# A change to a kernel

A Trainium2 kernel in raw Bass. Each change is traced through the code before it is run; then its result is given, and at the end why.

## The inputs

From the reference program:

~~~python
kernel_name = 'mk_xattn_ffn_d1_seqx_r4_3f722a'
~~~

The reference program's inputs, by name, type and shape:

~~~text
x: float32 [4, 512, 256]
ctx_1024: float32 [4, 512, 256]
L0_xattn_igate_kernel: float32 [768, 8]
L0_xattn_igate_bias: float32 [8]
L0_xattn_fgate_kernel: float32 [768, 8]
L0_xattn_fgate_bias: float32 [8]
L0_ffn_w_router: float32 [256, 32]
L0_ffn_w_gate: float32 [32, 256, 256]
L0_ffn_w_up: float32 [32, 256, 256]
L0_ffn_w_down: float32 [32, 256, 256]
~~~

## The kernel

This version passes the check below. Parts that the changes do not touch are left out, as marked.

~~~python
from contextlib import ExitStack
import concourse.bass as bass
from concourse import mybir
ALU = mybir.AluOpType
ACT = mybir.ActivationFunctionType
F32 = mybir.dt.float32
BF16 = mybir.dt.bfloat16
I32 = mybir.dt.int32
U32 = mybir.dt.uint32
AX_X = mybir.AxisListType.X
P = 128
NEG = -1.0e30
LN_EPS = 1e-5
NORM_EPS = 1e-6
def build(nc, x, ctx_in, ik, ib, fk, fb, w_router, w_gate, w_up, w_down, consts, out):
    B, S, D = x.shape
    NH = ik.shape[1]
    HD = D // NH
    H1 = HD + 1
    CH = S // P
    NT = B * CH
    G = D // P
    HG = P // HD
    E = w_gate.shape[0]
    T = B * S
    C = -(-5 * T // (4 * E))
    SLOTS = E * C
    ROW = D + 4
    CW = 96
    NSLOT = 11
    LAG = 5
    CHOSEN = LAG + CH + 1
    xbuf = nc.dram_tensor("xbuf", [SLOTS, ROW], F32).ap()
# ... lines 34 to 37 left out
    with ExitStack() as stack:
        def sb(name, shape, dt=F32):
            return stack.enter_context(nc.sbuf_tensor(name, shape, dt))
        def psum(name, shape, dt=F32):
            return stack.enter_context(nc.psum_tensor(name, shape, dt))
        def sem(name):
            return stack.enter_context(nc.semaphore(name))
        W = sb("W", [P, NSLOT, 3, G, D])
# ... lines 46 to 82 left out
        NC = consts.shape[1]
# ... lines 84 to 96 left out
        R = B * NH
# ... lines 98 to 102 left out
        LATE = 5
        pool_f = qkT[:].rearrange("p a t -> p (a t)")
        NR = 16
        f = [0]
        def cut(n):
            f[0] += n
            return pool_f[:, f[0] - n:f[0]]
# ... lines 110 to 124 left out
        def xtT_ps(n):
            return (pmisc if n <= NT - LAG else pq[:, n % 4])[:, 0:G * P]
        def log_ps(n):
            return (pmisc if n <= NT - LAG else pq[:, n % 4])[:, G * P:G * P + CW]
        cnt_ps = pmisc[:, 256 + CW:256 + CW + CH * E]
        x_in = [sem(f"x_in{b}") for b in range(B)]
# ... lines 131 to 157 left out
        xtT_done, xtT_ready, log_done, log_ready = sem("xtT_done"), sem("xtT_ready"), sem("log_done"), sem("log_ready")
        route_step, lexp_in, lexp_ready, hot_ready, cnt_done, slot_ready = (
            sem("route_step"), sem("lexp_in"), sem("lexp_ready"), sem("hot_ready"), sem("cnt_done"), sem("slot_ready"))
        cnt_read = sem("cnt_read")
        rows_out = sem("rows_out")
        erow_in = [sem(f"erow_in{i}") for i in range(4)]
        e_xt, e_xtT_done, e_xtT, e_base = sem("e_xt"), sem("e_xtT_done"), sem("e_xtT"), sem("e_base")
# ... lines 165 to 171 left out
        def chunk(n):
            return slice(n * P, (n + 1) * P)
        PAIRS = NT // 2 - 1
        def first(u):
            return 2 * u if u <= PAIRS else PAIRS + u
        def chunks_of(u):
            return 2 if u < PAIRS else 1
        def unit_of(n):
            return n // 2 if n < 2 * PAIRS else n - PAIRS
        def halves(u):
            return slice(first(u) % 2, first(u) % 2 + chunks_of(u))
        def rows_of(u):
            return slice(first(u), first(u) + chunks_of(u))
        def sums_of(u):
            return slice(first(u) % 4, first(u) % 4 + chunks_of(u))
        def n_state(n):
            return (n // CH) * (CH - 1) + min(n % CH + 1, CH - 1)
        @block.sync
        def _(sp):
# ... lines 191 to 210 left out
            def load_expert(e):
                s = e % NSLOT
                for m, w in enumerate((w_gate, w_up, w_down)):
                    sp.dma_start(W[:, s, m, :, :], w[e].rearrange("(p g) f -> p g f", g=G)).then_inc(w_in[s], 16)
            for e in range(NSLOT - LATE):
                load_expert(e)
            def store_base(n):
                sp.wait_ge(base_ready, n + 1)
                sp.dma_start(out_t[:, n, :], base[:, n % 2, :]).then_inc(base_out[n % 2], 16)
            def spread_queries(n):
                if n == 0:
                    sp.wait_ge(zeros_set, 2)
                    sp.wait_ge(qk_copied, NT)
                if n >= 2:
                    sp.wait_ge(scores_done, n - 1)
                for h in range(HG):
                    r = slice(h * HD, (h + 1) * HD)
                    sp.dma_start(qm[r, n % 2, :, h, :], qT[r, :, chunk(n)]).then_inc(qm_in[n % 2], 16)
# ... lines 229 to 244 left out
            def load_rows(q):
                sp.dma_start(erow[0:C, 4 * q % NR:4 * q % NR + 4, :],
                             xbuf[4 * q * C:4 * (q + 1) * C, :].rearrange("(e c) r -> c e r", c=C)
                             ).then_inc(erow_in[q % 4], 16)
            sp.wait_ge(rows_out, 16 * NT)
            for q in range(NR // 4):
                load_rows(q)
            for e in range(E):
                if e % 4 == 3 and e // 4 + NR // 4 < E // 4:
                    for i in range(4):
                        sp.wait_ge(e_stored[i], 16 * (e // 4 + 1))
                    load_rows(e // 4 + NR // 4)
                if e + NSLOT < E:
                    sp.wait_ge(e_y, e + 1)
                    load_expert(e + NSLOT)
            for i in range(4):
                sp.wait_ge(e_stored[i], 16 * (E // 4))
        @block.gpsimd
        def _(pool):
            nc.gpsimd.memset(xinit[:], 0.0).then_inc(init_set, 1)
            pool.wait_ge(init_set, 1)
            nc.gpsimd.iota(xinit[:, D + 3:D + 4].bitcast(I32), pattern=[[0, 1]], base=T,
                           channel_multiplier=0).then_inc(init_set, 1)
            nc.gpsimd.iota(rowsX[:, :, D + 3].bitcast(I32), pattern=[[P, NT]], base=0,
                           channel_multiplier=1).then_inc(idset, 1)
            nc.gpsimd.memset(wr[:], 0.0).then_inc(zeros_set, 1)
            nc.gpsimd.memset(ve[:], 1.0).then_inc(ones_set, 1)
            nc.gpsimd.memset(Wflat[0:R, NSLOT - 1, 2 * S:3 * S], 1.0).then_inc(ones_set, 1)
            nc.gpsimd.memset(qm[:], 0.0).then_inc(zeros_set, 1)
            pool.wait_ge(cst_in, 16)
            for b in range(B):
                pool.wait_ge(ln1_ready, b + 1)
                v = mv1[:, b * CH:(b + 1) * CH, 1]
                nc.gpsimd.tensor_tensor(v, v, neghalf[:, 0:CH], ALU.pow).then_inc(rstd1_ready, 1)
            def broadcast_m(n, s):
                b, c = divmod(n, CH)
                pool.wait_ge(m_in[b], 16)
                if n >= 5:
                    pool.wait_ge(own_done, n - 4)
                for signal, count in ((mb_ready, n),
                                      (r_ready, (s - 1) // 2), (rstd_ready, (s - 2) // 2)):
                    if count > 0:
                        pool.wait_ge(signal, count)
                v = decay[:, n % 5, :].rearrange("p (h i) -> p h i", i=P)
                nc.gpsimd.partition_broadcast(v, m_seq[32 * b:32 * b + 1, :, c, :], channels=P).then_inc(mb_raw, 1)
                pool.wait_ge(mb_raw, n + 1)
                nc.gpsimd.affine_select(out=v, in_=v, compare_op=ALU.is_ge, fill=NEG, base=0,
                                        pattern=[[0, NH], [1, P]], channel_multiplier=-1).then_inc(mb_ready, 1)
            pool.wait_ge(ones_set, 2)
            pool.wait_ge(zeros_set, 2)
            broadcast_m(0, 0)
            broadcast_m(1, 0)
            broadcast_m(2, 0)
            def scatter_rows(b):
                pool.wait_ge(slot_ready, b + 1)
                if b == 0:
                    pool.wait_ge(init_out, 16)
                    pool.wait_ge(idset, 1)
                for n in range(b * CH, (b + 1) * CH):
                    nc.gpsimd.indirect_dma_start(
                        out=xbuf, out_offset=bass.IndirectOffsetOnAxis(ap=slot[:, n:n + 1], axis=0),
                        in_=rowsX[:, n, :], in_offset=None, bounds_check=SLOTS - 1,
                        oob_is_err=False).then_inc(rows_out, 16)
            def head_scale(u):
                pool.wait_ge(z_ready, u + 1)
                nc.gpsimd.tensor_tensor(small[:, 4 + u % 2, halves(u)].rearrange("p c h -> p (c h)"),
                                        small[:, 2 + u % 2, halves(u)].rearrange("p c h -> p (c h)"),
                                        neghalf[:, 0:NH * chunks_of(u)], ALU.pow).then_inc(r_ready, 1)
            def row_scale(u):
                pool.wait_ge(var_ready, u + 1)
                v = rowsX[:, rows_of(u), D + 1]
                nc.gpsimd.tensor_tensor(v, v, neghalf[:, 0:chunks_of(u)], ALU.pow).then_inc(rstd_ready, 1)
            for s in range(NT):
                if s + 3 < NT:
                    broadcast_m(s + 3, s)
                elif s >= NT - 2:
                    scatter_rows(s - NT + 2)
                if s % 2 == 0 and s >= 2:
                    head_scale((s - 2) // 2)
                if s % 2 == 1 and s >= 3:
                    row_scale((s - 3) // 2)
            for u in (PAIRS, PAIRS + 1):
                head_scale(u)
            for u in (PAIRS, PAIRS + 1):
                row_scale(u)
            scatter_rows(B - 2)
            scatter_rows(B - 1)
            for e in range(E + 2):
                if e < E:
                    pool.wait_ge(e_xt, e + 1)
                    if e >= 4:
                        pool.wait_ge(e_out, e - 3)
                    nc.gpsimd.tensor_tensor(ebase[0:C, e % 4, :], erow[0:C, e % NR, 0:D], ext[0:C, e % 2, :],
                                            ALU.add).then_inc(e_base, 1)
                d = e - 2
                if d == 0:
                    for i in range(2):
                        pool.wait_ge(base_out[i], 16 * NT // 2)
                if d >= 0:
                    pool.wait_ge(e_out, d + 1)
                    nc.gpsimd.indirect_dma_start(
                        out=out_rows, out_offset=bass.IndirectOffsetOnAxis(
                            ap=erow[0:C, d % NR, D + 3:D + 4].bitcast(U32), axis=0),
                        in_=eout[0:C, d % 4, :], in_offset=None, bounds_check=T - 1,
                        oob_is_err=False).then_inc(e_stored[d % 4], 16)
        @block.scalar
        def _(act):
            for n in range(NT):
                act.wait_ge(tr1_ready, n + 1)
                nc.scalar.copy(qkT[:, :, chunk(n)],
                               pq[:, n % 4, :].rearrange("p (a t) -> p a t", t=P)).then_inc(qk_copied, 1)
            act.wait_ge(gatesT_done, 1)
            act.wait_ge(par_in2, 16 * (1 + 2 * B))
            nc.scalar.activation(logf[0:R, :], pearly[R:2 * R, :], ACT.Abs, bias=bias[R:2 * R, 0:1]).then_inc(act_gate, 1)
            act.wait_ge(act_gate, 1)
            nc.scalar.activation(logf[0:R, :], logf[0:R, :], ACT.Exp, scale=-1.0).then_inc(act_gate, 1)
            act.wait_ge(act_gate, 2)
            nc.scalar.activation(logf[0:R, :], logf[0:R, :], ACT.Ln, bias=1.0).then_inc(softplus_ready, 1)
            act.wait_ge(args_ready, 1)
            nc.scalar.activation(args[0:3 * R, :], args[0:3 * R, :], ACT.Exp).then_inc(exps_ready, 1)
            act.wait_ge(tokT_done, 1)
            nc.scalar.copy(tok[:], pstate[:].rearrange("p (c r) -> p c r", c=CH)).then_inc(tok_ready, 1)
            act.wait_ge(tok_ready, 1)
            def values(n):
                if n % CH == 0:
                    act.wait_ge(c_in[n // CH], 16)
                if n >= 4:
                    act.wait_ge(own_done, n - 3)
                    act.wait_ge(vp_ready, n_state(n - 4))
                nc.scalar.copy(ve[:, n % 4, 0:NH * H1].rearrange("p (h d) -> p h d", h=NH)[:, :, 0:HD],
                               ctxN[:, n, :].rearrange("p (h d) -> p h d", h=NH)).then_inc(ve_ready, 1)
            act.wait_ge(ones_set, 1)
            def decay_of(n):
                b, c = divmod(n, CH)
                act.wait_ge(mb_ready, n + 1)
                for h in range(NH):
                    v = decay[:, n % 5, h * P:(h + 1) * P]
                    last = nc.scalar.activation(v, v, ACT.Exp,
                                                bias=tok[:, c, 3 * R + b * NH + h:3 * R + b * NH + h + 1])
                last.then_inc(exp_done, 1)
            def squares(u):
                act.wait_ge(hs_ready, first(u) + chunks_of(u))
                if 1 <= u <= PAIRS:
                    act.wait_ge(z_ready, u)
                nc.scalar.activation(sq[:, halves(u)], hs[:, sums_of(u), :, 0:HD], ACT.Square,
                                     scale=float(HD) ** -0.5).then_inc(sq_ready, 1)
            def norm_x1(n):
                act.wait_ge(coef_ready, unit_of(n) + 1)
                if n >= 2:
                    act.wait_ge(xtT_done, n - 1)
                nc.scalar.activation(xt[:, n % 2, :], rowsX[:, n, 0:D], ACT.Identity, bias=bcoef[:, n, 1:2],
                                     scale=rowsX[:, n, D + 1:D + 2]).then_inc(xt_ready, 1)
            def copy_x1(n):
                act.wait_ge(xtT_done, n + 1)
                if n >= 2:
                    act.wait_ge(log_done, n - 1)
                nc.scalar.copy(xtT[:, n % 2], xtT_ps(n).rearrange("p (g t) -> p g t", g=G)).then_inc(xtT_ready, 1)
            def base_rows(n):
                act.wait_ge(coef_ready, unit_of(n) + 1)
                if n >= 2:
                    act.wait_ge(base_out[n % 2], 16 * (n // 2))
                nc.scalar.activation(base[:, n % 2, :], rowsX[:, n, 0:D], ACT.Identity,
                                     bias=bcoef[:, n, 1:2], scale=bcoef[:, n, 0:1]).then_inc(base_ready, 1)
            def copy_logits(n):
                act.wait_ge(log_done, n + 1)
                if n >= CH and n % CH == 0:
                    act.wait_ge(hot_ready, n // CH)
                nc.scalar.copy(logits[:, n % CH, :], log_ps(n)[:, 0:E]).then_inc(log_ready, 1)
            def exp_logits(b):
                act.wait_ge(lexp_in, b + 1)
                nc.scalar.activation(lwork[:, 1], lwork[:, 0], ACT.Exp).then_inc(lexp_ready, 1)
            values(0)
            values(1)
            decay_of(0)
            for s in range(NT):
                if s + 1 < NT:
                    decay_of(s + 1)
                if s + 2 < NT:
                    values(s + 2)
                if s >= LAG:
                    norm_x1(s - LAG)
                if s >= LAG + 1:
                    copy_logits(s - LAG - 1)
                if s >= CHOSEN and (s - CHOSEN) % CH == 0:
                    exp_logits((s - CHOSEN) // CH)
                if s >= LAG:
                    copy_x1(s - LAG)
                if s % 2 == 0 and s >= 2:
                    squares((s - 2) // 2)
                if s == NT - 1:
                    squares(PAIRS)
                if s >= LAG:
                    base_rows(s - LAG)
            n = NT - LAG
            norm_x1(n)
            copy_logits(n - 1)
            copy_x1(n)
            squares(PAIRS + 1)
            copy_logits(n)
            norm_x1(n + 1)
            norm_x1(n + 2)
            copy_x1(n + 1)
            copy_x1(n + 2)
            norm_x1(n + 3)
            norm_x1(n + 4)
            copy_x1(n + 3)
            exp_logits(B - 2)
            copy_logits(n + 1)
            copy_logits(n + 2)
            copy_logits(n + 3)
            copy_x1(n + 4)
            copy_logits(n + 4)
            base_rows(n)
            base_rows(n + 1)
            exp_logits(B - 1)
            for i in range(2, LAG):
                base_rows(n + i)
            for e in range(E):
                act.wait_ge(e_gu, e + 1)
                if e >= 2:
                    act.wait_ge(e_h, e - 1)
                nc.scalar.activation(esil[:, e % 2],
                                     pq[:, e % 2, 0:G * CW].rearrange("p (g c) -> p g c", g=G)[:, :, 0:C],
                                     ACT.Silu).then_inc(e_sil, 1)
        @block.tensor
        def _(pe):
            def gates(n):
                pe.wait_ge(qk_copied, n + 1)
                for i in range(2 * G):
                    last = nc.tensor.matmul(pown[:, n * 2 * NH:n * 2 * NH + CW], qkT[:, i, chunk(n)], wg[:, i, :],
                                            start=(i == 0), stop=(i == 2 * G - 1))
                last.then_inc(gates_done, 1)
            pe.wait_ge(cst_in, 16)
            for n in range(NT):
                if n % CH == 0:
                    pe.wait_ge(c_in[n // CH], 16)
                pe.wait_ge(xn_ready, n + 1)
                if n >= 4:
                    pe.wait_ge(qk_copied, n - 3)
                for i in range(2 * G):
                    src = xn[:, n % 4, i * P:(i + 1) * P] if i < G else ctxN[:, n, (i - G) * P:(i - G + 1) * P]
                    last = nc.tensor.transpose(pq[:, n % 4, i * P:(i + 1) * P], src, ident)
                last.then_inc(tr1_ready, 1)
                if n == 1:
                    pe.wait_ge(wg_ready, 3)
                if n >= 1:
                    gates(n - 1)
            gates(NT - 1)
            pe.wait_ge(gates_copied, 1)
            for c in range(CH):
                last = nc.tensor.transpose(pearly[0:2 * R, chunk(c)], gsb[:, c * 2 * R:(c + 1) * 2 * R], ident)
            last.then_inc(gatesT_done, 1)
            def scores(n):
                pe.wait_ge(qm_in[n % 2], 16 * HG * (n // 2 + 1))
                if n >= 2:
                    pe.wait_ge(c_ready, n - 1)
                for g in range(G):
                    last = nc.tensor.matmul(pq[:, 2 * (n % 2) + g, :], kT[:, g, chunk(n)],
                                            qm[:, n % 2, g].rearrange("p h i -> p (h i)"), start=True, stop=True)
                last.then_inc(scores_done, 1)
            scores(0)
            scores(1)
            pe.wait_ge(exps_ready, 1)
            pe.wait_ge(args_ready, 2)
            for c in range(CH):
                last = nc.tensor.transpose(pstate[:, chunk(c)], args[:, chunk(c)], ident)
            last.then_inc(tokT_done, 1)
            pe.wait_ge(chsel_ready, 1)
            nc.tensor.matmul(pmisc[:, 0:2 * B * G], headrow[R:2 * R, :], gsb[R:2 * R, 0:2 * B * G],
                             start=True, stop=True).then_inc(chdec_done, 1)
            def outputs(n):
                c = n % CH
                if c > 0:
                    pe.wait_ge(state_ready, n_state(n - 1))
                    if n_state(n - 1) > 1:
                        pe.wait_ge(carried_ready, n_state(n - 1) - 1)
                    for g in range(G):
                        w = HG * H1
                        last = nc.tensor.matmul(early[:, g * w:(g + 1) * w], qT[:, g, chunk(n)],
                                                state[:, n_state(n - 1) % 2, g, :], start=True, stop=True)
                    last.then_inc(early_done, 1)
                pe.wait_ge(c_ready, n + 1)
                pe.wait_ge(ve_ready, n + 1)
                if n == 0:
                    pe.wait_ge(gates_copied, 1)
                else:
                    pe.wait_ge(hs_ready, n)
                for h in range(NH):
                    last = nc.tensor.matmul(pown[:, h * H1:h * H1 + CW], decay[:, n % 5, h * P:(h + 1) * P],
                                            ve[:, n % 4, h * H1:h * H1 + CW], start=True, stop=True)
                last.then_inc(own_done, 1)
            def state_sum(n):
                k = n_state(n)
                pe.wait_ge(vp_ready, k)
                if k > 1:
                    pe.wait_ge(fresh_ready, k - 1)
                else:
                    pe.wait_ge(tok_ready, 1)
                w = HG * H1
                for g in range(G):
                    last = nc.tensor.matmul(pstate[:, g * w:(g + 1) * w], ctxN[:, n, g * P:(g + 1) * P],
                                            vp[:, k % 2, g * HG:(g + 1) * HG, :].rearrange("p h d -> p (h d)"),
                                            start=True, stop=True)
                last.then_inc(state_done, 1)
            def router(n):
                pe.wait_ge(xtT_ready, n + 1)
                if n == 0:
                    pe.wait_ge(par_in2, 16 * (1 + 2 * B))
                for g in range(G):
                    last = nc.tensor.matmul(log_ps(n), xtT[:, n % 2, g, :], wr[:, g, :], start=(g == 0),
                                            stop=(g == G - 1))
                last.then_inc(log_done, 1)
            def counts(b):
                pe.wait_ge(hot_ready, b + 1)
                for t in range(CH):
                    o_ = cnt_ps[:, t * E:(t + 1) * E]
                    nc.tensor.matmul(o_, ones, hotsum[:], start=True, stop=False)
                    for u in range(t):
                        nc.tensor.matmul(o_, ones, hot[:, b, u, :], start=False, stop=False)
                    last = nc.tensor.matmul(o_, tri, hot[:, b, t, :], start=False, stop=True)
                last.then_inc(cnt_done, 1)
            def transpose_x1(n):
                pe.wait_ge(xt_ready, n + 1)
                if n == 0:
                    pe.wait_ge(chdec_ready, 1)
                for g in range(G):
                    last = nc.tensor.transpose(xtT_ps(n)[:, g * P:(g + 1) * P], xt[:, n % 2, g * P:(g + 1) * P], ident)
                last.then_inc(xtT_done, 1)
            for s in range(NT):
                if s >= 2:
                    scores(s)
                if s % CH < CH - 1:
                    state_sum(s)
                if s >= LAG + 1:
                    if s > CHOSEN:
                        pe.wait_ge(cnt_read, (s - CHOSEN - 1) // CH + 1)
                    router(s - LAG - 1)
                if s >= 1:
                    outputs(s - 1)
                if s >= LAG:
                    if s > LAG:
                        pe.wait_ge(log_ready, s - LAG)
                    transpose_x1(s - LAG)
                if s >= CHOSEN and (s - CHOSEN) % CH == 0:
                    pe.wait_ge(xtT_ready, s - LAG + 1)
                    counts((s - CHOSEN) // CH)
            n = NT - LAG
            pe.wait_ge(cnt_read, B - 2)
            router(n - 1)
            outputs(NT - 1)
            pe.wait_ge(log_ready, n)
            transpose_x1(n)
            router(n)
            pe.wait_ge(c_ready, NT)
            transpose_x1(n + 1)
            transpose_x1(n + 2)
            router(n + 1)
            router(n + 2)
            transpose_x1(n + 3)
            router(n + 3)
            pe.wait_ge(log_ready, n + 1)
            counts(B - 2)
            transpose_x1(n + 4)
            router(n + 4)
            pe.wait_ge(cnt_read, B - 1)
            counts(B - 1)
            def e_transpose(e):
                pe.wait_ge(e_xt, e + 1)
                if e >= 2:
                    pe.wait_ge(e_xtT, e - 1)
                bank = (pown, pearly)[e % 2]
                v = ext[0:C, e % 2, :].rearrange("c (p g) -> c g p", g=G)
                for g in range(G):
                    last = nc.tensor.transpose(bank[:, g * C:(g + 1) * C], v[:, g, :], ident[0:C, 0:C])
                last.then_inc(e_xtT_done, 1)
            def e_gate_up(e):
                s = e % NSLOT
                pe.wait_ge(w_in[s], 48 * (e // NSLOT + 1))
                pe.wait_ge(e_pad, 1)
                pe.wait_ge(e_xtT, e + 1)
                if e >= 2:
                    pe.wait_ge(e_h, e - 1)
                for m in range(2):
                    for j in range(G):
                        o_ = pq[:, e % 2, (m * G + j) * CW:(m * G + j + 1) * CW]
                        for g in range(G):
                            w = W[:, s, m, g, :].rearrange("p (m j) -> p j m", j=G)[:, j, :]
                            last = nc.tensor.matmul(o_, w, extT[:, e % 2, g, :], start=(g == 0), stop=(g == G - 1))
                last.then_inc(e_gu, 1)
            def e_down(e):
                pe.wait_ge(e_h, e + 1)
                if e >= 2:
                    pe.wait_ge(e_out, e - 1)
                for j in range(G):
                    last = nc.tensor.matmul(pq[0:C, 2 + e % 2, 0:D], ehT[:, e % 2, j, :], W[:, e % NSLOT, 2, j, :],
                                            start=(j == 0), stop=(j == G - 1))
                last.then_inc(e_y, 1)
            pe.wait_ge(rows_out, 16 * NT)
            pe.wait_ge(fresh_ready, n_state(NT - 1))
            for _ in range(8):
                nc.tensor.matmul(pstate[:, 0:P], ident, ident, start=True, stop=True)
            e_transpose(0)
            for e in range(E):
                if e + 1 < E:
                    e_transpose(e + 1)
                e_gate_up(e)
                if e >= 1:
                    e_down(e - 1)
            e_down(E - 1)
        @block.vector
        def _(dve):
            V = nc.vector
            V.memset(wg[:], 0.0).then_inc(wg_ready, 1)
            V.memset(hotsum[:], 0.0).then_inc(cstb_set, 1)
            def xn_of(b):
                dve.wait_ge(rstd1_ready, b + 1)
                for n in range(b * CH, (b + 1) * CH):
                    if n >= 4:
                        dve.wait_ge(tr1_ready, n - 3)
                    V.tensor_scalar(xn[:, n % 4, :], rowsX[:, n, 0:D], mv1[:, n, 0:1], mv1[:, n, 1:2],
                                    ALU.subtract, ALU.mult).then_inc(xn_ready, 1)
            for b in range(B):
                dve.wait_ge(x_in[b], 16)
                for n in range(b * CH, (b + 1) * CH):
                    V.bn_stats(st1[:, n, :], rowsX[:, n, 0:D]).then_inc(gate_step, 1)
                for n in range(b * CH, (b + 1) * CH):
                    dve.wait_ge(gate_step, CH * 2 * b + b + n - b * CH + 1)
                    V.bn_aggr(mv1[:, n, :], st1[:, n, :]).then_inc(gate_step, 1)
                dve.wait_ge(gate_step, b * (2 * CH + 1) + 2 * CH)
                v = mv1[:, b * CH:(b + 1) * CH, 1]
                V.tensor_scalar(v, v, LN_EPS, None, ALU.add).then_inc(ln1_ready, 1)
                V.engine_nop().then_inc(gate_step, 1)
                if b > 1:
                    xn_of(b - 1)
                elif b == 0:
                    xn_of(0)
                    dve.wait_ge(wg_ready, 1)
                    dve.wait_ge(par_in, 16 * 2)
                    wgs = wg[:, :, 0:2 * NH].rearrange("p a (i h) -> p a i h", i=2)
                    V.tensor_copy(wgs[:, 0:G], wg_in[:, 0:G]).then_inc(wg_ready, 1)
                    V.tensor_tensor(wgs[:, G:2 * G], wg_in[:, G:2 * G], wg_in[:, 2 * G:3 * G],
                                    ALU.add).then_inc(wg_ready, 1)
                    dve.wait_ge(cst_in, 16)
                    V.tensor_copy(cstb[:], tri_f).then_inc(cstb_set, 1)
            xn_of(B - 1)
            gs = [B * (2 * CH + 1)]
            def step(ins):
                gs[0] += 1
                ins.then_inc(gate_step, 1)
                dve.wait_ge(gate_step, gs[0])
            dve.wait_ge(gates_done, NT)
            for c in range(CH):
                last = V.tensor_copy(gsb[:, c * 2 * R:(c + 1) * 2 * R].rearrange("p (g b h) -> p g b h", g=2, b=B),
                                     pgate[:, c])
            last.then_inc(gates_copied, 1)
            dve.wait_ge(act_gate, 1)
            dve.wait_ge(gatesT_done, 1)
            dve.wait_ge(par_in2, 16 * (1 + 2 * B))
            V.tensor_scalar(gates_sb[0:2 * R, :], pearly[0:2 * R, :], bias[:, 0:1], None,
                            ALU.add).then_inc(gatesT_copied, 1)
            dve.wait_ge(gatesT_copied, 1)
            step(V.tensor_scalar(cumf[0:R, :], gates_sb[R:2 * R, :], 0.0, None, ALU.min))
            dve.wait_ge(softplus_ready, 1)
            step(V.tensor_tensor(logf[0:R, :], cumf[0:R, :], logf[0:R, :], ALU.subtract))
            dve.wait_ge(ones_set, 2)
            step(V.tensor_tensor_scan(cumf[0:R, :], one_row[0:R, :], logf[0:R, :], 0.0, ALU.mult, ALU.add))
            step(V.tensor_tensor(a_row[0:R, :], gates_sb[0:R, :], cumf[0:R, :], ALU.subtract))
            step(V.tensor_tensor_scan(m_row[0:R, :], a_row[0:R, :], a_row[0:R, :], -3.0e38, ALU.max, ALU.max))
            V.tensor_scalar(one_row[0:R, :], m_row[0:R, :], -1.0, None, ALU.mult).then_inc(m_ready, 1)
            mr = m_row[0:R, :].rearrange("p (c i) -> p c i", c=CH)
            ar = a_row[0:R, :].rearrange("p (c i) -> p c i", c=CH)
            ends = mr[:, :, P - 1:P].broadcast_to([R, CH, P])
            A = args[:].rearrange("p (c i) -> p c i", c=CH)
            V.tensor_tensor(A[0:R], ar, ends, ALU.subtract)
            V.memset(A[R:2 * R, 0, :], 0.0)
            V.tensor_tensor(A[R:2 * R, 1:CH, :], mr[:, 0:CH - 1, P - 1:P].broadcast_to([R, CH - 1, P]), mr[:, 1:CH, :],
                            ALU.subtract)
            V.scalar_tensor_tensor(out=args[2 * R:3 * R, :], in0=cumf[0:R, :], scalar=-1.0, in1=m_row[0:R, :],
                                   op0=ALU.mult, op1=ALU.subtract).then_inc(args_ready, 1)
            V.tensor_copy(args[3 * R:4 * R, :], a_row[0:R, :]).then_inc(args_ready, 1)
            dve.wait_ge(exps_ready, 1)
            sel = gsb[R:2 * R, 0:2 * B * G].rearrange("p (g k) -> p g k", k=2)
            V.tensor_tensor(sel, bgmask[R:2 * R, :].unsqueeze(2).broadcast_to([R, B * G, 2]),
                            A[R:2 * R, 1:3, P - 1:P].rearrange("p a b -> p b a").broadcast_to([R, B * G, 2]),
                            ALU.mult).then_inc(chsel_ready, 1)
            dve.wait_ge(chdec_done, 1)
            V.tensor_copy(chdec[:], pmisc[:, 0:2 * B * G].rearrange("p (g k) -> p g k", k=2)).then_inc(chdec_ready, 1)
            dve.wait_ge(tok_ready, 1)
            dve.wait_ge(chdec_ready, 1)
            def decay_scores(n):
                dve.wait_ge(scores_done, n + 1)
                dve.wait_ge(exp_done, n + 1)
                V.scalar_tensor_tensor(out=decay[:, n % 5, :],
                                       in0=pq[:, 2 * (n % 2):2 * (n % 2) + 2, :].rearrange("p g i -> p (g i)"),
                                       scalar=float(HD) ** -0.5, in1=decay[:, n % 5, :],
                                       op0=ALU.mult, op1=ALU.mult).then_inc(c_ready, 1)
            def combine(n):
                b, c = divmod(n, CH)
                if n >= 4:
                    dve.wait_ge(norm_step, n // 2 - 1)
                ow = own.rearrange("p (h d) -> p h d", h=NH)
                if c > 0:
                    w = tok[:, c, R + b * NH:R + (b + 1) * NH].unsqueeze(2).broadcast_to([P, NH, H1])
                    dve.wait_ge(early_done, n_state(n - 1))
                    V.tensor_tensor(carried[:], early.rearrange("p (h d) -> p h d", h=NH), w,
                                    ALU.mult).then_inc(carried_ready, 1)
                    dve.wait_ge(carried_ready, n_state(n - 1))
                    dve.wait_ge(own_done, n + 1)
                    V.tensor_tensor(hs[:, n % 4], ow, carried[:], ALU.add).then_inc(hs_ready, 1)
                else:
                    dve.wait_ge(own_done, n + 1)
                    V.tensor_copy(hs[:, n % 4], ow).then_inc(hs_ready, 1)
            def normalizer(u):
                b, c = divmod(first(u), CH)
                dve.wait_ge(hs_ready, first(u) + chunks_of(u))
                total = hs[:, sums_of(u), :, HD]
                n0, mean_sq = small[:, 0, halves(u)], small[:, 1, halves(u)]
                link(V.scalar_tensor_tensor(out=n0, in0=total, scalar=-1.0, in1=total, op0=ALU.mult, op1=ALU.max))
                link(V.tensor_tensor(n0, n0, tok[:, c:c + chunks_of(u), 2 * R + b * NH:2 * R + (b + 1) * NH], ALU.max))
                link(V.tensor_scalar(n0, n0, NORM_EPS, None, ALU.add))
                link(V.tensor_tensor(n0, n0, n0, ALU.mult))
                dve.wait_ge(sq_ready, u + 1)
                link(V.tensor_reduce(mean_sq, sq[:, halves(u)], AX_X, ALU.add))
                if u >= 2:
                    dve.wait_ge(r_ready, u - 1)
                V.scalar_tensor_tensor(out=small[:, 2 + u % 2, halves(u)], in0=n0, scalar=1e-6, in1=mean_sq,
                                       op0=ALU.mult, op1=ALU.add).then_inc(z_ready, 1)
            links = [0]
            def link(ins):
                links[0] += 1
                ins.then_inc(route_step, 1)
                dve.wait_ge(route_step, links[0])
            def scaled_values(n):
                b, c = divmod(n, CH)
                dve.wait_ge(ve_ready, n + 1)
                if n_state(n) > 2:
                    dve.wait_ge(state_done, n_state(n) - 2)
                w = tok[:, c, b * NH:(b + 1) * NH].unsqueeze(2).broadcast_to([P, NH, H1])
                V.tensor_tensor(vp[:, n_state(n) % 2],
                                        ve[:, n % 4, 0:NH * H1].rearrange("p (h d) -> p h d", h=NH), w,
                                        ALU.mult).then_inc(vp_ready, 1)
            def update_state(n):
                k = n_state(n)
                b, c = divmod(n, CH)
                dve.wait_ge(state_done, k)
                if k > 1:
                    dve.wait_ge(state_ready, k - 1)
                if c == 0:
                    if k > 1:
                        dve.wait_ge(early_done, k - 1)
                    V.tensor_tensor(state[:, k % 2].rearrange("p g w -> p (g w)"), pstate[:, 0:G * HG * H1],
                                    blockmask, ALU.mult).then_inc(fresh_ready, 1)
                    dve.wait_ge(fresh_ready, k)
                    V.engine_nop().then_inc(state_ready, 1)
                    return
                V.tensor_tensor(fresh[:], pstate[:, 0:G * HG * H1], blockmask, ALU.mult).then_inc(fresh_ready, 1)
                dve.wait_ge(fresh_ready, k)
                dve.wait_ge(early_done, max(1, k - 2))
                w = HG * H1
                for g in range(G):
                    last = V.scalar_tensor_tensor(out=state[:, k % 2, g, :], in0=state[:, (k - 1) % 2, g, :],
                                                  scalar=chdec[:, b * G + g, c - 1:c], in1=fresh[:, g * w:(g + 1) * w],
                                                  op0=ALU.mult, op1=ALU.add)
                last.then_inc(state_ready, 1)
            def residual(u):
                dve.wait_ge(r_ready, u + 1)
                hv = hs[:, sums_of(u)].rearrange("p c h d -> p (c h) d")[:, :, 0:HD]
                rs = small[:, 4 + u % 2, halves(u)].rearrange("p c h -> p (c h)")
                V.tensor_tensor(hv, hv, rs.unsqueeze(2).broadcast_to([P, NH * chunks_of(u), HD]),
                                ALU.mult).then_inc(scaled_ready, 1)
                dve.wait_ge(scaled_ready, u + 1)
                x3 = rowsX[:, rows_of(u), 0:D].rearrange("p c (h d) -> p c h d", h=NH)
                V.tensor_tensor(x3, x3, hs[:, sums_of(u), :, 0:HD], ALU.add).then_inc(norm_step, 1)
                dve.wait_ge(norm_step, u + 1)
                ns = range(first(u), first(u) + chunks_of(u))
                for n in ns:
                    last = V.bn_stats(st2[:, n % 2, :], rowsX[:, n, 0:D])
                link(last)
                for n in ns:
                    last = V.bn_aggr(rowsX[:, n, D:D + 2], st2[:, n % 2, :])
                link(last)
                v = rowsX[:, rows_of(u), D + 1]
                V.tensor_scalar(v, v, LN_EPS, None, ALU.add).then_inc(var_ready, 1)
            def norm_coefs(u):
                dve.wait_ge(rstd_ready, u + 1)
                mean, rstd = (rowsX[:, rows_of(u), D + i] for i in range(2))
                V.tensor_scalar(bcoef[:, rows_of(u), 0], rstd, 1.0, None, ALU.add)
                V.scalar_tensor_tensor(out=bcoef[:, rows_of(u), 1], in0=mean, scalar=-1.0, in1=rstd,
                                       op0=ALU.mult, op1=ALU.mult).then_inc(coef_ready, 1)
            def choose(b):
                dve.wait_ge(log_ready, (b + 1) * CH)
                mx, fm = rsm[:, 0, :], rsm[:, 2, :]
                def wide(v):
                    return v.unsqueeze(2).broadcast_to([P, CH, E])
                link(V.tensor_reduce(mx, logits[:], AX_X, ALU.max))
                V.tensor_tensor(lwork[:, 0], logits[:], wide(mx), ALU.subtract).then_inc(lexp_in, 1)
                dve.wait_ge(lexp_in, b + 1)
                link(V.scalar_tensor_tensor(out=lwork[:, 2], in0=lwork[:, 0], scalar=0.0,
                                            in1=rev.unsqueeze(1).broadcast_to([P, CH, E]), op0=ALU.is_ge, op1=ALU.mult))
                link(V.tensor_reduce(fm, lwork[:, 2], AX_X, ALU.max))
                link(V.tensor_tensor(hot[:, b], lwork[:, 2], wide(fm), ALU.is_equal))
                V.engine_nop().then_inc(hot_ready, 1)
            def gate_of(b):
                g3 = rsm[:, 1, :]
                dve.wait_ge(lexp_ready, b + 1)
                link(V.tensor_reduce(g3, lwork[:, 1], AX_X, ALU.add))
                link(V.reciprocal(rowsX[:, b * CH:(b + 1) * CH, D + 2], g3))
            def place(b):
# ... lines 853 to 860 left out
                link(V.tensor_tensor(sl, sl, over, ALU.add))
                V.tensor_scalar(slot[:, b * CH:(b + 1) * CH], sl, float(E * C), None, ALU.add).then_inc(slot_ready, 1)
                if b + 1 < B:
                    with nc.allow_low_precision(reason="counts up to 16 are exact in bfloat16"):
# ... lines 865 to 902 left out
            def e_norm(e):
                if e % 4 == 0:
                    dve.wait_ge(erow_in[e // 4 % 4], 16 * (e // NR + 1))
                if e >= 2:
                    dve.wait_ge(e_xtT_done, e - 1)
                    dve.wait_ge(e_base, e - 1)
                r = erow[0:C, e % NR, :]
                V.tensor_scalar(ext[0:C, e % 2, :], r[:, 0:D], r[:, D:D + 1], r[:, D + 1:D + 2],
                                ALU.subtract, ALU.mult).then_inc(e_xt, 1)
            def e_evac(e):
                dve.wait_ge(e_xtT_done, e + 1)
                if e >= 2:
                    dve.wait_ge(e_gu, e - 1)
                V.tensor_copy(extT[:, e % 2, :, 0:C], (pown, pearly)[e % 2][:, 0:G * C].rearrange(
                    "p (g c) -> p g c", g=G)).then_inc(e_xtT, 1)
            def e_mul(e):
                dve.wait_ge(e_sil, e + 1)
                if e >= 2:
                    dve.wait_ge(e_y, e - 1)
                V.tensor_tensor(ehT[:, e % 2],
                                pq[:, e % 2, G * CW:2 * G * CW].rearrange("p (g c) -> p g c", g=G)[:, :, 0:C],
                                esil[:, e % 2], ALU.mult).then_inc(e_h, 1)
            def e_combine(e):
                dve.wait_ge(e_y, e + 1)
                dve.wait_ge(e_base, e + 1)
                if e >= 4:
                    dve.wait_ge(e_stored[e % 4], 16 * (e // 4))
                V.scalar_tensor_tensor(out=eout[0:C, e % 4, :], in0=pq[0:C, 2 + e % 2, 0:D],
                                       scalar=erow[0:C, e % NR, D + 2:D + 3], in1=ebase[0:C, e % 4, :],
                                       op0=ALU.mult, op1=ALU.add).then_inc(e_out, 1)
# ... lines 933 to 946 left out
_INS = ['x', 'ctx_1024', 'L0_xattn_igate_kernel', 'L0_xattn_igate_bias', 'L0_xattn_fgate_kernel',
        'L0_xattn_fgate_bias', 'L0_ffn_w_router', 'L0_ffn_w_gate', 'L0_ffn_w_up', 'L0_ffn_w_down']
def shape_constants(B, D, NH, E):
    import numpy as np
    HD = D // NH
    G, HG, H1 = D // P, P // HD, HD + 1
    R = B * NH
# ... lines 954 to 956 left out
    blockmask = np.tile((p[:, None] // HD == head[None, :]) * HD ** -0.5, (1, G))
# ... lines 958 to 960 left out
    rev = np.tile(E - np.arange(E), (P, 1))
    before = (p[:, None] < p[None, :]) * 1.0
    return np.concatenate([ident, blockmask, headrow, bgmask, rev, before, np.ones((P, P)),
                           np.full((P, 2 * NH), -0.5)], axis=1).astype(np.float32)
def kernel(**inputs):
# ... lines 966 to 971 left out
    for name in _INS:
        a = _np.ascontiguousarray(inputs[name])
        arrays[f"in_{name}_dram"] = a
        args.append(nc.dram_tensor(f"in_{name}_dram", a.shape, _mybir.dt.from_np(a.dtype), kind="ExternalInput").ap())
# ... lines 976 to 978 left out
    args.append(nc.dram_tensor("in_consts_dram", c.shape, _mybir.dt.from_np(c.dtype), kind="ExternalInput").ap())
    args.append(nc.dram_tensor("out_0_dram", (b, s, d), _mybir.dt.float32, kind="ExternalOutput").ap())
# ... lines 981 to 984 left out
~~~

## The check

Each version is built for the chip and then run in the instruction-level simulator with its race detector on. The run must end, and the outputs must be finite and agree with the reference within bounds. A version can fail by a data race, a semaphore race, a deadlock, NaN or inf, wrong values, a read of memory that it has not written, or a refusal by the build. The simulator fills memory that was never written with NaN and refuses most reads of bytes that still belong to an earlier tile. The race detector takes semaphore waits and drains, with what follows from them, as order. Queue order serves between TensorE's matmuls and transposes, except in the row-tile case below; on another engine it does not order a compute instruction's write after an earlier compute instruction's read, whatever the distance. It also counts as data races, when nothing orders them, two engines on one PSUM bank and 32-partition quadrant, reads included; two matmuls from different row tiles of one tiling mode into one bank and quadrant; and two Pool instructions in which different Q7 cores both read or both write the same 16 partitions, the cores being counted from each operand's start partition. A wait on an engine's compute instruction covers its earlier compute instructions. Most reads of SBUF or PSUM bytes last written under another tensor's name are refused, padding included.

## Change 1, to the kernel above

~~~diff
--- before.py
+++ after.py
@@ -449,11 +449,9 @@
             norm_x1(n + 4)
             copy_x1(n + 3)
             exp_logits(B - 2)
-            copy_logits(n + 1)
-            copy_logits(n + 2)
-            copy_logits(n + 3)
             copy_x1(n + 4)
-            copy_logits(n + 4)
+            for i in range(1, LAG):
+                copy_logits(n + i)
             base_rows(n)
             base_rows(n + 1)
             exp_logits(B - 1)
@@ -503,7 +501,6 @@
                                             qm[:, n % 2, g].rearrange("p h i -> p (h i)"), start=True, stop=True)
                 last.then_inc(scores_done, 1)
             scores(0)
-            scores(1)
             pe.wait_ge(exps_ready, 1)
             pe.wait_ge(args_ready, 2)
             for c in range(CH):
@@ -571,7 +568,7 @@
                     last = nc.tensor.transpose(xtT_ps(n)[:, g * P:(g + 1) * P], xt[:, n % 2, g * P:(g + 1) * P], ident)
                 last.then_inc(xtT_done, 1)
             for s in range(NT):
-                if s >= 2:
+                if s >= 1:
                     scores(s)
                 if s % CH < CH - 1:
                     state_sum(s)
@@ -639,9 +636,9 @@
                     last = nc.tensor.matmul(pq[0:C, 2 + e % 2, 0:D], ehT[:, e % 2, j, :], W[:, e % NSLOT, 2, j, :],
                                             start=(j == 0), stop=(j == G - 1))
                 last.then_inc(e_y, 1)
-            pe.wait_ge(rows_out, 16 * NT)
+            pe.wait_ge(slot_ready, B)
             pe.wait_ge(fresh_ready, n_state(NT - 1))
-            for _ in range(8):
+            for _ in range(32):
                 nc.tensor.matmul(pstate[:, 0:P], ident, ident, start=True, stop=True)
             e_transpose(0)
             for e in range(E):
~~~

### Trace

1. Hunks in order.
 - ACT tail: `copy_x1(n + 4)` moves ahead of `copy_logits(n + 1..n + 3)`, and a loop over `range(1, LAG)` issues the four logits copies. Touched: `pq` banks, `xtT`, `logits`, `xtT_ready`, `log_ready`.
 - PE prologue: `scores(1)` is removed before the token transposes. Touched: `pq[:, 2:4]`, `qm[:, 1]`, `scores_done`.
 - PE main loop: the guard becomes `s >= 1`, so `scores(1)` is issued at s=1.
 - PE before the experts: the wait `rows_out >= 16 * NT` becomes `slot_ready >= B`, and the warm-up goes from 8 to 32 matmuls into `pstate[:, 0:P]`.

2. Sizes. The setup is partly left out, but the printed lines agree with CH=4 (`chdec[..., c-1:c]` with two entries), B=4 and NT=16 ("counts up to 16"), G=2, HG=4, NH=8 and E=32. Then n = NT-LAG = 11 and CHOSEN=10. The arguments below mostly need only the relations among these names.

3. Hunk 1, the new ACT order: `copy_x1(14)`, `exp_logits(2)`, `copy_x1(15)`, `copy_logits(12..15)`. The loop covers i=1..4, the same four copies in the same ascending order. So `log_ready` still counts from 12 to 16 in chunk order, and `copy_logits(15)` stays last.

4. Can `copy_x1(15)` now block the copies that its own producer needs? It waits for `xtT_done >= 16` and `log_done >= 14`.
 - The PE tail is `transpose_x1(14)`, `router(14)`, `pe.wait_ge(log_ready, n + 1)` (12), `counts(2)`, `transpose_x1(15)`, `router(15)`.
 - `router(14)` needs `xtT_ready` 15, from `copy_x1(14)`, earlier on ACT.
 - `log_ready` 12 comes from `copy_logits(11)`, earlier on ACT.
 - `counts(2)` needs `hot_ready` 3, from `choose(2)`, which needs `log_ready` 12. `exp_logits(2)`, also ahead of the copy, already depends on `choose(2)` through `lexp_in`.
 - `transpose_x1(15)` needs `xt_ready` 16, from `norm_x1(15)`, earlier on ACT. None of this needs copies 12 to 14, so no cycle forms.

5. Who consumes `log_ready` 13..15? The printed PE waits after the loop use 11 and 12. The printed DVE consumer is `choose(b)` with multiples of 4; `choose(3)` wants 16, which came last before as well. Delaying 12 to 14 starves nobody in print.

6. Does the delay expose a PSUM bank? `xtT_ps` and `log_ps` for 12, 13, 14, 15 use `pq` banks 0, 1, 2, 3. Results 12 to 14 wait in banks 0 to 2 while PE writes bank 3 for `transpose_x1(15)` and `router(15)`. `counts(2)` writes `pmisc`. In bank 3, `router(15)` waits for `xtT_ready >= 16`, so the ACT read of the transpose is complete before PE writes there again. The PSUM page of the Trainium skill makes bank times quadrant the collision unit, and no pair here shares a bank while unordered.

7. `xtT` reuse: `copy_x1(15)` overwrites `xtT[:, 1]`, which `router(13)` reads. `act.wait_ge(log_done, n - 1)` is 14, the completion of `router(13)`. For `logits`, `copy_logits(12)` keeps `act.wait_ge(hot_ready, 3)`, after DVE's last read of the previous batch; 13 to 15 follow that wait on ACT.

8. Do later PE writes to banks 0 to 3 still follow the delayed copies? `e_gate_up(0)` writes bank 0. PE has passed `counts(3)`, which waits for `hot_ready` 4, from `choose(3)`, which waited for `log_ready` 16. All four reads are complete by then.

9. Hunks 2 and 3: `scores(1)` waits for `qm_in[1] >= 64`; n=1 has no `c_ready` wait. Its banks 2 and 3 were last read by ACT's `qkT` copies, and `gates(NT - 1)` made PE wait for `qk_copied` 16. The trips become s=0: `state_sum(0)`; s=1: `scores(1)`, `state_sum(1)`, `outputs(0)`; s=2: `scores(2)`, as before. `scores_done` still rises one per chunk in order, so the counts of `decay_scores(n)` and `spread_queries(n)` (`scores_done, n - 1`) keep their meaning.

10. Can the move make a cycle? PE now passes `exps_ready`, `args_ready`, `chsel_ready` and `state_sum(0)` before `scores(1)`. The first three come from DVE and ACT gate work printed before any `decay_scores`. `state_sum(0)` needs `vp_ready` 1 from `scaled_values(0)`, which needs `ve_ready` 1; ACT issues `values(0)` right after the token copy. A cycle would need DVE to run `decay_scores(1)` before `scaled_values(0)`.

11. The DVE main loop is left out, as is part of the SP order around the `m_in` loads and `spread_queries`. What is printed limits the DVE loop: in the passing version `state_sum(1)` at s=1 precedes `scores(2)`, so DVE must run `scaled_values(1)` before `decay_scores(2)`, and likewise for each later chunk that has a state sum. Only a special prologue could break that for chunk 0; the printed lines show none.

12. SP side: `spread_queries(3)` waits for `scores_done` 2, now met later. The chain to `scores(1)` uses `qm_in[1]` from `spread_queries(1)`, which carries no `scores_done` wait, and the gate inputs. A cycle would need `state_sum(0)` to depend on a load queued behind `spread_queries(3)`; its printed inputs are `ctxN` and `vp`, it also waits for `tok_ready`, and chunk 0 of `ctxN` was already waited for by the first transposes. It closes on printed inputs.

13. Hunk 4, deadlock: `slot_ready` gains one per `place(b)`, at its `V.tensor_scalar(slot[...])`. `scatter_rows` already waits up to B. `place(3)` uses `counts(3)`, which PE issued before this wait. All increments come from DVE, so the value 4 has one meaning.

14. Does dropping `rows_out` on PE unguard data? The first expert access is `e_transpose(0)`, behind `e_xt >= 1`. `e_norm(0)` raises that after `erow_in[0]`, and SP issues the load after `sp.wait_ge(rows_out, 16 * NT)`. The dependency survives transitively. The target `pown` was last read by DVE's `combine`, earlier on the DVE queue than `e_norm(0)`; a wait on DVE covers it. `pearly` is covered in the same way for e=1. Weights keep `w_in`.

15. Warm-up: the matmuls may run earlier, while Pool scatters. Their target is `pstate`, whose last printed DVE read is guarded by `fresh_ready >= n_state(15)` = 12; ACT's `tok` copy precedes that through `tok_ready`. The other printed tensors in flight (`pmisc`, `pq`) have other names. Each matmul is `start=True, stop=True`, 128 columns of finite `ident`, within one bank; PE to PE stays in program order on one tile. Repeating it 32 times leaves nothing that is read afterwards.

16. Weighing. No printed line gives a fault. The riskiest new access is `copy_x1(15)` ahead of the held logits, closed by separate `pq` banks and by `log_done` 14 and `xtT_ready` 16. The remaining doubt is a hang through the unseen DVE prologue around `decay_scores(1)`. The forecast is a pass.

Verdict before the run: it passes the check (chance of passing: 88 in 100).

### Result

The version passed the check.

## Why change 1 passed

A near version failed with a semaphore race:

~~~text
SemaphoreRace: PE (I-2056) waits for semaphore $186 rows_out >= 224, which can be met by Pool (I-531) (incremented it to 16), Pool (I-534) (incremented it to 32), Pool (I-537) (incremented it to 48), Pool (I-540) (incremented it to 64), Pool (I-546) (incremented it to 80), Pool (I-549) (incremented it to 96), Pool (I-552) (incremented it to 112), Pool (I-555) (incremented it to 128), Pool (I-569) (incremented it to 144), Pool (I-572) (incremented it to 160), Pool (I-575) (incremented it to 176), Pool (I-578) (incremented it to 192), Pool (I-582) (incremented it to 208), Pool (I-585) (incremented it to 224) and also by Pool (I-537) (incremented it to 48), Pool (I-540) (incremented it to 64),  [cut]
~~~

From that version to this one:

~~~diff
--- before.py
+++ after.py
@@ -637,7 +637,7 @@
                                             start=(j == 0), stop=(j == G - 1))
                 last.then_inc(e_y, 1)
-            pe.wait_ge(rows_out, 16 * (NT - 2))
+            pe.wait_ge(slot_ready, B)
             pe.wait_ge(fresh_ready, n_state(NT - 1))
-            for _ in range(14):
+            for _ in range(32):
                 nc.tensor.matmul(pstate[:, 0:P], ident, ident, start=True, stop=True)
             e_transpose(0)
~~~

It could most easily have broken at PE's gate before the warm-up matmuls. The change replaces `pe.wait_ge(rows_out, 16 * NT)` by `pe.wait_ge(slot_ready, B)`.

The near version waited there for `rows_out, 16 * (NT - 2)`, which is 224, so NT is 16. Sixteen scatters each add 16 to `rows_out`, and the total is 256. The message lists one set of fourteen Pool DMAs that reaches 224 and says that another also can. That is a semaphore race by the message. The Trainium skill's DMA page agrees that completion is not first-in-first-out and that only the full increment tells that data has landed.

`slot_ready` has one source: one DVE `V.tensor_scalar(slot...)` per `place(b)`. The value B can be met only by all of them.

No data guard is lost. `e_transpose` still waits for `e_xt`, raised after `erow_in`, whose loads SP issues behind `sp.wait_ge(rows_out, 16 * NT)`, the full count. The 32 warm-up matmuls write only `pstate`, and `fresh_ready, n_state(NT - 1)` (12) covers DVE's last printed read of it.

In the ACT tail, the late logits copies read separate `pq` banks, and `copy_x1(n + 4)` needs none of them. The early `scores(1)` is only moved later.

On a chip. No chip run of this version is shown, and a pass in the simulator leaves that open.

The trace in hindsight. The forecast was right. Steps 13 and 14 decided it: `slot_ready` has one source, and the row data stays behind SP's full-count wait. Recounted values hold: `log_done` 14 for `copy_x1(15)`, `qm_in[1]` at 64, `n_state(15)` = 12; NT = 16 also follows from the message's 224.

Steps 10 to 12 rested on the left-out DVE main loop and part of the SP order. The pass settles that no hang arises there in the simulator. Step 13's use of `counts(3)` in `place(3)` and step 14's `own` and `early` views of `pown` and `pearly` also rest on left-out lines. The trace did not contrast a partial `rows_out` count, which the near run shows.

To carry over. When a wait on a semaphore shared by several DMAs in flight is loosened, check whether the new value can be met by different subsets; move the wait to a counter raised by one engine's compute instructions only after finding the wait or drain that still guards the data.
